# A change to a kernel

A Trainium2 kernel in raw Bass. Each change is traced through the code before it is run; then its result is given, and at the end why.

## The inputs

From the reference program:

~~~python
kernel_name = 'mk_gnn_resnorm_d1_gnn_r8_2c6a2f'
~~~

The reference program's inputs, by name, type and shape:

~~~text
x: float32 [6250, 128]
src: int32 [106250]
dst: int32 [106250]
edge_attr_128: float32 [106250, 128]
L0_gnn_W1_ni: float32 [128, 128]
L0_gnn_W1_nj: float32 [128, 128]
L0_gnn_W1_fij: float32 [128, 128]
L0_gnn_W1_node: float32 [128, 128]
L0_gnn_attn1: float32 [128]
L0_gnn_W2_ni: float32 [128, 128]
L0_gnn_W2_nj: float32 [128, 128]
L0_gnn_W2_fij: float32 [128, 128]
L0_gnn_W2_node: float32 [128, 128]
L0_gnn_attn2: float32 [128]
~~~

## The kernel

This version passes the check below. Parts that the changes do not touch are left out, as marked.

~~~python
import concourse.bass as bass
from concourse import mybir
from contextlib import ExitStack
N, E, D = 6250, 106250, 128
P = 128
TG = 4
GC = 8
GS = 4
WIN = 42
TC = TG * GC
W = TG * P
CH = -(-E // (TC * P))
NT = CH * TC
NG = CH * GC
NS = -(-(N + P) // W)
NP = NS * W
XB = 3
BIG = 1e38
SLOPE = 0.2
EPS = 1e-5
LAG = GC + 5
NB = 121
LEAD = 56
TAIL = 256
SORTED = "dst lies in [0, N], its padding at N"
class Layer:
    def __init__(self, sem, gathered, n, edges_in, proj, table, h1_out):
# ... lines 28 to 48 left out
        self.num_made = sem(f"num_made{n}")
        self.num_added = sem(f"num_added{n}")
        self.dve_step = sem(f"dve_step{n}")
        self.slab_in = sem(f"slab_in{n}")
# ... lines 53 to 69 left out
    def __init__(self, sem, name):
        self.high = sem(f"{name}_high")
        self.rest = sem(f"{name}_rest")
        self.middle = sem(f"{name}_middle")
        self.low = sem(f"{name}_low")
        self.stored = [sem(f"{name}_stored{q}") for q in range(4)]
class Steps:
    def __init__(self, eng, sem):
        self.eng, self.sem, self.base, self.k = eng, sem, 0, 0
    def __call__(self, ins):
        self.k += 1
        ins.then_inc(self.sem, 1)
        self.eng.wait_ge(self.sem, self.base + self.k)
def slab_at(k):
    if isinstance(k, int) and k == 0:
        return 0, (2 * NB - LEAD) // 2
    if isinstance(k, int) and k == CH - 1:
        return N - TAIL, TAIL // 2
    return k * (2 * NB) - LEAD, NB
def above(eng, sem, value):
    if not isinstance(value, int) or value > 0:
        eng.wait_ge(sem, value)
def program(nc, eT, xT, xrows, idxC, dstT, dstC, dst8, ends, w_fij1, w_ni1, w_nj1, w_node1, attn1,
            w_fij2, w_ni2, w_nj2, w_node2, attn2, out):
    f32, bf16, i32 = mybir.dt.float32, mybir.dt.bfloat16, mybir.dt.int32
    ALU, ACT = mybir.AluOpType, mybir.ActivationFunctionType
    PE_, DVE_, SP_ = mybir.EngineType.PE, mybir.EngineType.DVE, mybir.EngineType.SP
    proj = [nc.dram_tensor(f"proj{n}", [NP, 3 * D], bf16, kind="Internal").ap() for n in (1, 2)]
    x_table = nc.dram_tensor("x_table", [NP, 2 * D], f32, kind="Internal").ap()
    h0_table = nc.dram_tensor("h0_table", [NP, 2 * D], f32, kind="Internal").ap()
    h1T = nc.dram_tensor("h1T", [NG, P, W], f32, kind="Internal").ap()
    relrow = nc.dram_tensor("relrow", [NG, W], bf16, kind="Internal").ap()
    relrow_g = nc.dram_tensor("relrow_g", [NG, W], bf16, kind="Internal").ap()
    ctx = ExitStack()
    with ctx:
        def sb(name, shape, dt=f32):
            return ctx.enter_context(nc.sbuf_tensor(name, shape, dt))
        def pb(name):
            return ctx.enter_context(nc.psum_tensor(name, [P, W], f32))
        def sem(name):
            return ctx.enter_context(nc.semaphore(name))
        ident = sb("ident", [P, P])
        iota_row = sb("iota_row", [P, P])
        iota_col = sb("iota_col", [P, 1])
        iota_win = sb("iota_win", [P, 1])
        ones = sb("ones", [P, P])
        zero_row = sb("zero_row", [1, P], bf16)
        wts = sb("wts", [P, 8, P])
        attn = sb("attn", [P, 2])
        attn_at = sb("attn_at", [P, 2, 2 * TC - 1])
        FIJ, NI, NJ, NODE = 0, 1, 2, 3
        dst_rows = sb("dst_rows", [TC, P], i32)
        rel_col = sb("rel_col", [P, NT], bf16)
        fits = sb("fits", [1, 4], i32)
        span = sb("span", [1, NG])
        widest = sb("widest", [1, 1])
        base_row = sb("base_row", [1, NT], i32)
        group_row = sb("group_row", [1, NG], i32)
        part_row = sb("part_row", [1, NG], i32)
        cont = sb("cont", [1, NT + 1], bf16)
        keepA = sb("keepA", [1, NT + 1], bf16)
        keepE = sb("keepE", [1, NT + 1], bf16)
        penC = sb("penC", [1, NT + 1], bf16)
        penA = sb("penA", [1, NT + 1], bf16)
        penE = sb("penE", [1, NT + 1], bf16)
        edge_in = [sb(f"edge_in{g}", [P, W]) for g in range(GS)]
        window = [sb(f"window{g}", [P, 3 * TG, P], bf16) for g in range(GS)]
        rel_bc = [sb(f"rel_bc{g}", [P, W], bf16) for g in range(GS)]
        xsrc = [sb(f"xsrc{b}", [P, TC, 2 * P]) for b in range(XB)]
        idx_slot = [sb(f"idx_slot{b}", [P, TC], i32) for b in range(XB)]
        onehot = [sb(f"onehot{s}", [P, W], bf16) for s in range(2)]
        zc = [sb(f"zc{s}", [P, W]) for s in range(2)]
        h1 = [sb(f"h1_{s}", [P, W]) for s in range(GS)]
        fT = [sb(f"fT{s}", [P, W]) for s in range(2)]
        amat = [sb(f"amat{s}", [P, TG, P]) for s in range(2)]
        numT = sb("numT", [P, NP])
        score_sb = sb("score_sb", [TC, P])
        keep = sb("keep", [TC, P + 1])
        pen = sb("pen", [TC, P + 1])
        isF = sb("isF", [TC, P])
        isL = sb("isL", [TC, P])
        penF = sb("penF", [TC, P])
        penL = sb("penL", [TC, P])
        scanF = sb("scanF", [TC, P])
        scanB = sb("scanB", [TC, P])
        seg = sb("seg", [TC, P])
        aexp = sb("aexp", [TC, P])
        cd = sb("cd", [TC, 2])
        rowC = sb("rowC", [1, TC + 1])
        rowD = sb("rowD", [1, TC])
        sumC = sb("sumC", [1, TC + 1])
        sumD = sb("sumD", [1, TC])
        u1 = sb("u1", [1, TC])
        u2 = sb("u2", [1, TC])
        u3 = sb("u3", [1, TC])
        ecar = sb("ecar", [1, 2])
        cfac = sb("cfac", [1, 1])
        rcol = sb("rcol", [P, TC])
        wcol = sb("wcol", [P, TC + 1])
        relc = sb("relc", [P, TC])
        hx = sb("hx", [P, 2 * TAIL])
        hs, xslab = hx[:, 0:TAIL], hx[:, TAIL:2 * TAIL]
        nrows = sb("nrows", [P, 2, 2 * P])
        nparts = sb("nparts", [P, 2, 3, P], bf16)
        nrest = sb("nrest", [P, 2, P])
        flat2 = xsrc[2][:, :, :].rearrange("p b d -> p (b d)")
        slab = [flat2[:, q * W:(q + 1) * W] for q in range(4)]
        part_ni = [flat2[:, (4 + q) * W:(5 + q) * W].rearrange("p (b d) -> p b d", d=P) for q in range(4)]
        part = [flat2[:, 8 * W + q * (3 * W // 2):8 * W + (q + 1) * (3 * W // 2)].bitcast(bf16)
                .rearrange("p (b h d) -> p b h d", h=3, d=P) for q in range(4)]
        rest = amat
        xsT = [nrows[:, :, :].rearrange("p b d -> p (b d)"), hx[:, :]]
        ahead = sb("ahead", [1, CH])
        dst8_t = numT[0:NT // 8, 0:8 * P].bitcast(i32).rearrange("p (a e) -> p a e", e=P)
        rel8 = numT[0:NT // 8, 8 * P:12 * P].bitcast(bf16).rearrange("p (a e) -> p a e", e=P)
        rel8g = numT[0:NT // 8, 12 * P:16 * P].bitcast(bf16).rearrange("p (a w) -> p a w", w=W)
        last_row = numT[0:1, 16 * P:16 * P + NT].bitcast(i32)
        whole = numT[0:1, 24 * P:24 * P + NT + 1]
        dst_col = numT[:, 32 * P:32 * P + NT].bitcast(i32)
        base_all = numT[:, 40 * P:40 * P + NT].bitcast(i32)
        stats = sb("stats", [P, 2, 6])
        mv = sb("mv", [P, 2, 2])
        std = sb("std", [P, 2])
        rstd = sb("rstd", [P, 2])
        shift = sb("shift", [P, 2])
        bXT, bX2, bSC, bSM = pb("bXT"), pb("bX2"), pb("bSC"), pb("bSM")
        pair = [ctx.enter_context(nc.psum_tensor(f"pair{s}", [P, 2 * W], f32)) for s in range(2)]
        bZ = [p[:, 0:W] for p in pair]
        bAG = [p[:, W:2 * W] for p in pair]
        both = [p[:, :].rearrange("p (b h d) -> p b h d", h=2, d=P) for p in pair]
        END_F, END_B = bSM[0:1, 128:128 + TC], bSM[0:1, 160:160 + TC]
        CD = bSM[0:TC, 192:194]
        SEND_F, SEND_B = bSM[0:1, 224:224 + TC], bSM[0:1, 256:256 + TC]
        SCD = bSM[0:TC, 288:290]
        ACOL, TCOL, CCOL = bSM[:, 320:320 + TC], bSM[:, 352:352 + TC], bSM[:, 384:385]
        pe_passed, dve_passed, pool_passed = sem("pe_passed"), sem("dve_passed"), sem("pool_passed")
        sp_passed = sem("sp_passed")
        const_in = sem("const_in")
        idx_in = [sem(f"idx_in{b}") for b in range(XB)]
        graph_in = sem("graph_in")
        rel8_in = sem("rel8_in")
        const_made = sem("const_made")
        iota_made = sem("iota_made")
        rel8_made = sem("rel8_made")
        rel_stored = sem("rel_stored")
        fits_made = sem("fits_made")
        attn_made = sem("attn_made")
        rel_made = sem("rel_made")
        dve_pro = sem("dve_pro")
        gathered = [[sem(f"gathered{b}_{g}") for g in range(GC)] for b in range(XB)]
        L1 = Layer(sem, gathered, 1, eT, proj[0], x_table[0:N, :], h1T)
        L2 = Layer(sem, gathered, 2, h1T, proj[1], h0_table[0:N, :], None)
        four = lambda name: [sem(f"{name}{q}") for q in range(4)]
        p_in = four("p_in")
        p_made = sem("p_made")
        p_ni_copied = sem("p_ni_copied")
        p_ni_stored = four("p_ni_stored")
        x_copied = sem("x_copied")
        p_parts = Parts(sem, "p")
        pad_copied = sem("pad_copied")
        num_zero = sem("num_zero")
        block = ctx.enter_context(nc.Block())
        consts = [w_fij1, w_ni1, w_nj1, w_node1, w_fij2, w_ni2, w_nj2, w_node2]
        rows4 = lambda t, m: t[bass.ds(m * W, W), :].rearrange("(b p) d -> p b d", p=P)
        slot_uses = [(NS + 3 - q) // 4 for q in range(4)]
        def slabs(eng, body):
            for m in range(4):
                body(m, m % 2, m, 0)
            turns = NS // 4 - 1
            with eng.Fori(0, turns) as j:
                for q in range(4):
                    body(j * 4 + (4 + q), q % 2, q, j + 1)
            for m in range(4 + 4 * turns, NS):
                body(m, m % 2, m % 4, m // 4)
        def reached(m, first):
            return not isinstance(m, int) or m >= first
        def back(m, q, t, by):
            return m - by, (q - by) % 2, (q - by) % 4, t if q >= by else t - 1
        def act_parts(act, made, parts, table, m, q, t, lag):
            if reached(m, lag) and not (isinstance(m, int) and m >= NS + lag):
                k, s, u, w = back(m, q, t, lag)
                act.wait_ge(made, k + 1)
                above(act, parts.stored[u], w * 16)
                nc.scalar.copy(part[u][:, :, 0, :], both[s][:, :, 1, :]).then_inc(parts.high, 1)
            if reached(m, lag + 1) and not (isinstance(m, int) and m >= NS + lag + 1):
                k, s, u, w = back(m, q, t, lag + 1)
                act.wait_ge(parts.rest, k + 1)
                nc.scalar.copy(part[u][:, :, 1, :], rest[s][:, :, :]).then_inc(parts.middle, 1)
            if reached(m, lag + 2):
                k, s, u, w = back(m, q, t, lag + 2)
                act.wait_ge(parts.low, k + 1)
                act.dma_start(rows4(table, k), part[u].rearrange("p b h d -> p b (h d)")
                              ).then_inc(parts.stored[u], 16)
        def dve_parts(dve, parts, m, q, t, lag):
            if reached(m, lag) and not (isinstance(m, int) and m >= NS + lag):
                k, s, u, w = back(m, q, t, lag)
                above(dve, parts.low, k - 1)
                dve.wait_ge(parts.high, k + 1)
                nc.vector.tensor_tensor(rest[s][:, :, :], both[s][:, :, 1, :], part[u][:, :, 0, :], ALU.subtract
                                        ).then_inc(parts.rest, 1)
            if reached(m, lag + 1):
                k, s, u, w = back(m, q, t, lag + 1)
                dve.wait_ge(parts.middle, k + 1)
                nc.vector.tensor_tensor(part[u][:, :, 2, :], rest[s][:, :, :], part[u][:, :, 1, :], ALU.subtract
                                        ).then_inc(parts.low, 1)
        @block.sync
        def _(sp):
            sp.dma_start(idx_slot[0][:, :], idxC[0, :, :]).then_inc(idx_in[0], 16)
            sp.dma_start(dst8_t[:, :, :], dst8).then_inc(rel8_in, 16)
# ... lines 279 to 284 left out
            def slab_in(arrived, used):
                def body(m, s, q, t):
                    above(sp, used, m - 3)
                    sp.dma_start(slab[q], xT[:, bass.ds(m * W, W)]).then_inc(arrived[q], 16)
                return body
            def ni_out(m, q):
                sp.wait_ge(p_ni_copied, m + 1)
                sp.dma_start(rows4(x_table, m)[:, :, D:2 * D], part_ni[q]).then_inc(p_ni_stored[q], 16)
            slab_p = slab_in(p_in, p_made)
            def project(m, s, q, t):
                slab_p(m, s, q, t)
                if reached(m, 3):
                    ni_out(m - 3, (q - 3) % 4)
# ... lines 298 to 305 left out
            def slab_load(L, k):
                at, nb = slab_at(k)
                if L.n == 2 and isinstance(k, int) and k == 0:
                    sp.wait_ge(L1.h_made, CH)
                above(sp, L.h_made, k)
                sp.sem_inc(sp_passed, 1)
                sp.dma_start(xslab[:, 0:2 * nb], xT[:, bass.ds(at, 2 * nb)]).then_inc(L.slab_in, 16)
            def load_edges(L, n, q, narrow):
                sp.dma_start(edge_in[q][:, :], L.edges_in[bass.ds(n, 1), :, :].rearrange(
                    "o p w -> (o p) w")).then_inc(L.loaded[q], 16)
                sp.dma_start(rel_bc[q][:, :], (relrow_g if narrow else relrow)[bass.ds(n, 1), :].partition_broadcast(P)
                             ).then_inc(L.loaded[q], 16)
            def load_layer(L, narrow):
                def first_nodes(row, at, count, most):
                    _, first = nc.values_load_multi_w_load_instructions(
                        row[0:1, bass.ds(at, count)], engines=(SP_,), min_val=0, max_val=most,
                        skip_runtime_bounds_check_because=SORTED)
                    return first
# ... lines 324 to 357 left out
            def store_h1(L, n, q):
                sp.wait_ge(L.h1_made, n + 1)
                sp.dma_start(L.h1_out[bass.ds(n, 1), :, :].rearrange("o p w -> (o p) w"), h1[q][:, :]
                             ).then_inc(L.h1_stored[q], 16)
# ... lines 362 to 392 left out
            def either(L):
                with sp.If(fit == 1):
                    layer(L, True)
                with sp.Else():
                    layer(L, False)
# ... lines 398 to 407 left out
        def _(pool):
            nc.gpsimd.iota(iota_row[:, :], [[1, P]], base=0, channel_multiplier=0,
                           allow_small_or_imprecise_dtypes=True).then_inc(iota_made, 1)
            nc.gpsimd.iota(iota_col[:, :], [[0, 1]], base=0, channel_multiplier=1,
                           allow_small_or_imprecise_dtypes=True).then_inc(iota_made, 1)
            nc.gpsimd.memset(ones[:, :], 1.0).then_inc(iota_made, 1)
            nc.gpsimd.memset(zero_row[:, :], 0.0).then_inc(iota_made, 1)
            pool.wait_ge(iota_made, 4)
            nc.gpsimd.affine_select(out=ident[:, :], in_=ones[:, :], compare_op=ALU.is_equal, fill=0.0,
                                    base=0, pattern=[[-1, P]], channel_multiplier=1).then_inc(const_made, 1)
            def layer(L):
# ... lines 419 to 443 left out
                with pool.Fori(0, turns) as j:
                    for b in range(XB):
                        chunk(j * XB + (XB + b), b, True, j + 1)
                for c in range(XB + turns * XB, CH):
                    chunk(c, c % XB, True, c // XB)
            layer(L1)
            pool.wait_ge(L1.slab_stored, 16 * CH)
            layer(L2)
        @block.scalar
        def _(act):
            for k, w in enumerate(consts):
                act.dma_start(wts[:, k, :], w).then_inc(const_in, 16)
            act.dma_start(attn[:, 0:1], attn1).then_inc(const_in, 16)
            act.dma_start(attn[:, 1:2], attn2).then_inc(const_in, 16)
# ... lines 458 to 460 left out
            def project(m, s, q, t):
                act_parts(act, p_made, p_parts, proj[0], m, q, t, 0)
# ... lines 463 to 481 left out
            def slab_middle(L, k):
                at, nb = slab_at(k)
                act.wait_ge(L.rest, k + 1)
                nc.scalar.copy(nparts[0:nb, :, 1, :], nrest[0:nb, :, :]).then_inc(L.middle, 1)
            def slab_std(L, k):
                at, nb = slab_at(k)
                act.wait_ge(L.var_made, k + 1)
                nc.scalar.activation(std[0:nb, :], std[0:nb, :], ACT.Sqrt).then_inc(L.std_made, 1)
            def slab_out(L, k):
                at, nb = slab_at(k)
                act.wait_ge(L.norm_made, k + 1)
                above(act, L.slab_stored, k * 16)
                for b in range(2):
                    last = nc.scalar.activation(nrows[0:nb, b, 0:P], bX2[0:nb, b * P:b * P + P], ACT.Identity,
                                                bias=shift[0:nb, b:b + 1], scale=rstd[0:nb, b:b + 1])
                last.then_inc(L.out_made, 1)
            def slab_rows(L, k):
                at, nb = slab_at(k)
                act.wait_ge(L.ni_copied, k + 1)
                act.dma_start(h0_table[bass.ds(at, 2 * nb), :].rearrange("(b p) d -> p b d", p=nb),
                              nrows[0:nb, :, :]).then_inc(L.slab_stored, 16)
            def slab_store(L, k):
                at, nb = slab_at(k)
                rows = lambda t: t[bass.ds(at, 2 * nb), :].rearrange("(b p) d -> p b d", p=nb)
                if L.n == 2:
                    act.wait_ge(L.out_made, k + 1)
                    act.dma_start(rows(out), nrows[0:nb, :, 0:P]).then_inc(L.slab_stored, 16)
                    return
                if not (isinstance(k, int) and k == CH - 1):
                    slab_rows(L, k)
                act.wait_ge(L.low, k + 1)
                act.dma_start(rows(proj[1]), nparts[0:nb, :, :, :].rearrange("p b h d -> p b (h d)")
                              ).then_inc(L.proj_stored, 16)
            def layer(L, narrow):
# ... lines 516 to 536 left out
                def copy_rows(n, s):
                    act.wait_ge(L.xt_made, n + 1)
                    above(act, L.z_made, n - 1)
                    nc.scalar.copy(xsT[s][:, :], bXT[:, :]).then_inc(L.xt_copied, 1)
                def turn(c, front, soft):
                    for g in range(GC):
                        slot(c, g, front, soft)
                def whole_slab(k):
                    if L.n == 1:
                        slab_copies(L, k)
                        slab_middle(L, k)
                    else:
                        slab_std(L, k)
                        slab_out(L, k)
                    slab_store(L, k)
                if L.n == 1:
                    copy_rows(0, 0)
                for c in range(4):
                    turn(c, True, c >= 1)
                with act.Fori(4, CH - 1) as c:
                    turn(c, True, True)
                turn(CH - 1, True, True)
                turn(CH, False, True)
                turn(CH + 1, False, False)
                if not narrow:
                    whole_slab(0)
                    with act.Fori(1, CH - 1) as k:
                        whole_slab(k)
                whole_slab(CH - 1)
            act.wait_ge(fits_made, 1)
            fit = nc.scalar.value_load(fits[0:1, 0:1], min_val=0, max_val=1)
            def either(L):
                with act.If(fit == 1):
                    layer(L, True)
                with act.Else():
                    layer(L, False)
            either(L1)
            either(L2)
        @block.tensor
        def _(pe):
            mm, tp = nc.tensor.matmul, nc.tensor.transpose
            pe.wait_ge(const_made, 1)
            pe.wait_ge(const_in, 16 * 10)
            def project(m, s, q, t):
                pe.wait_ge(p_in[q], (t + 1) * 16)
                above(pe, p_parts.rest, m - 1)
                above(pe, p_ni_copied, m - 1)
                for b in range(TG):
                    last = mm(both[s][:, b, :, :], slab[q][:, b * P:b * P + P], wts[:, NI:NJ + 1, :],
                              start=True, stop=True)
                last.then_inc(p_made, 1)
            slabs(pe, project)
            def layer(L, narrow):
                ready = 48 if narrow else 96
                fij, ni = wts[:, (L.n - 1) * 4 + FIJ, :], wts[:, (L.n - 1) * 4 + NI, :]
                def transposed_rows(n):
                    b, g = n // GC, n % GC
                    pe.wait_ge(L.gathered[b][g], 16 * TG)
                    above(pe, L.xt_copied, n)
                    for i in range(TG):
                        last = tp(bXT[:, i * P:i * P + P], xsrc[b][:, g * TG + i, 0:P], ident[:, :])
                    last.then_inc(L.xt_made, 1)
                def z_sum(c, g, b, rounds):
                    x_only = L.n == 1 and isinstance(c, int) and c < 2
                    n, s, q = c * GC + g, g % 2, g % GS
                    above(pe, L.f_made if L.h1_out is None else L.h1_made, n - 1)
                    pe.wait_ge(L.loaded[q], (c * (GC // GS) + g // GS + 1) * ready)
                    mm(bZ[s][:, :], fij, edge_in[q][:, :], start=True, stop=False)
                    if x_only:
                        pe.wait_ge(L.xt_copied, n + 1)
                        mm(bZ[s][:, :], ni, xsT[s][:, :], start=False, stop=False)
                    else:
                        uses = rounds + (L.uses_before[b] + 1)
                        pe.wait_ge(L.gathered[b][g], uses * (16 * TG))
                        for i in range(TG):
                            mm(bZ[s][:, i * P:i * P + P], xsrc[b][:, g * TG + i, P:2 * P], ident[:, :],
                                      start=False, stop=False, is_transpose=True, skip_group_check=True)
                    pe.wait_ge(L.onehot_made, n + 1)
                    if narrow:
                        last = mm(bZ[s][:, :], window[q][:, 0, :], onehot[s][:, :], start=False, stop=True)
                    else:
                        for i in range(TG):
                            for part in range(3):
                                mm(bZ[s][:, i * P:i * P + P], window[q][:, 3 * i + part, :],
                                   onehot[s][:, i * P:i * P + P], start=False, stop=False, skip_group_check=True)
                        last = mm(bZ[s][:, :], zero_row[:, :], onehot[s][0:1, :], start=False, stop=True)
                    last.then_inc(L.z_made, 1)
                def scores(c, g):
                    n, s = c * GC + g, g % 2
                    pe.wait_ge(L.f_made, n + 1)
                    if g == 0:
                        above(pe, L.score_copied, c)
                    for i in range(TG):
                        t = g * TG + i
                        last = mm(bSC[0:TC, 0:P], attn_at[:, L.n - 1, TC - 1 - t:2 * TC - 1 - t],
                                  fT[s][:, i * P:i * P + P], start=t == 0, stop=t == TC - 1)
                    last.then_inc(L.score_made, 1)
                def partial(k, g, b):
                    n, s = k * GC + g, g % 2
                    pe.wait_ge(L.a_made, n + 1)
                    above(pe, L.num_added, n - 1)
                    for i in range(TG):
                        rows = xsrc[b][:, g * TG + i, 0:P]
                        if narrow:
                            last = mm(bAG[s][:, 0:WIN], rows, amat[s][:, i, 0:WIN],
                                      start=i == 0, stop=i == TG - 1)
                        else:
                            last = mm(bAG[s][:, i * P:i * P + P], rows, amat[s][:, i, :], start=True, stop=True)
                    last.then_inc(L.num_made, 1)
                def ends_to_row(k, step, f, b):
                    pe.wait_ge(L.soft_dve, k * 6 + step)
                    pe.sem_inc(pe_passed, 1)
                    tp(f, scanF[:, P - 1:P], ident[0:TC, 0:TC])
                    tp(b, scanB[:, 0:1], ident[0:TC, 0:TC]).then_inc(L.soft_pe, 1)
                def row_to_cols(k, step, cols, c_row, d_row):
                    pe.wait_ge(L.soft_dve, k * 6 + step)
                    pe.sem_inc(pe_passed, 1)
                    tp(cols[:, 0:1], c_row[0:1, 0:TC], ident[0:1, 0:1])
                    tp(cols[:, 1:2], d_row[0:1, 0:TC], ident[0:1, 0:1]).then_inc(L.soft_pe, 1)
                def weights_to_cols(k):
                    pe.wait_ge(L.soft_dve, k * 6 + 6)
                    pe.sem_inc(pe_passed, 1)
                    tp(ACOL, aexp[:, :], ident[0:TC, 0:TC])
                    tp(TCOL, seg[:, :], ident[0:TC, 0:TC])
                    mm(CCOL, ones[0:1, :], cfac[0:1, 0:1], start=True, stop=True).then_inc(L.soft_pe, 1)
                def slab_sum(k, added):
                    at, nb = slab_at(k)
                    pe.wait_ge(L.num_added, added)
                    if L.n == 1:
                        above(pe, L.rows_copied, k)
                    else:
                        above(pe, L.h_made, k)
                        if isinstance(k, int) and k == 0:
                            pe.wait_ge(L1.rows_copied, CH)
                    mm(bXT[:, 0:2 * nb], wts[:, (L.n - 1) * 4 + NODE, :], numT[:, bass.ds(at, 2 * nb)],
                       start=True, stop=True).then_inc(L.sum_made, 1)
                def slab_rest(k):
                    at, nb = slab_at(k)
                    block = lambda b: hs[:, b * nb:b * nb + nb]
                    pe.wait_ge(L.h_made, k + 1)
                    if L.n == 2:
                        if isinstance(k, int) and k == 0:
                            pe.wait_ge(L1.rest, CH)
                        above(pe, L.out_made, k)
                        for b in range(2):
                            last = tp(bX2[0:nb, b * P:b * P + P], block(b), ident[:, :])
                        last.then_inc(L.rows_made, 1)
                        return
                    for b in range(2):
                        last = tp(bXT[0:nb, b * P:b * P + P], block(b), ident[:, :])
                    last.then_inc(L.rows_made, 1)
                    above(pe, L.rest, k)
                    for b in range(2):
                        last = mm(bX2[0:nb, 2 * b * P:2 * (b + 1) * P], block(b), wts[:, 4 + NI:4 + NJ + 1, :],
                                  start=True, stop=True)
                    last.then_inc(L.proj_made, 1)
                def turn(c, b, rounds, front, soft):
                    for g in range(GC):
                        n = c * GC + g
                        if front:
                            z_sum(c, g, b, rounds)
                        if soft:
                            if g == 2:
                                row_to_cols(c - 1, 2, CD, rowC, rowD)
                            if g == 3:
                                ends_to_row(c - 1, 4, SEND_F, SEND_B)
                            if g == 4:
                                weights_to_cols(c - 1)
                        if g == 0:
                            if soft:
                                scores(c - 1, GC - 1)
                        elif front:
                            scores(c, g - 1)
                        if soft and g == 1:
                            ends_to_row(c - 1, 1, END_F, END_B)
                        if L.n == 1 and isinstance(c, int) and n < 2 * GC - 1:
                            transposed_rows(n + 1)
                        if narrow and not (isinstance(c, int) and not 2 <= c <= CH):
                            if g == 6:
                                slab_sum(c - 2, (c - 1) * GC)
                            if g == 7:
                                slab_rest(c - 2)
                        if not (isinstance(c, int) and not 0 <= n - LAG < NG):
                            late = g < LAG - GC
                            partial(c - 2 if late else c - 1, (g - LAG) % GC, (b - (2 if late else 1)) % XB)
                        if soft and g == 3:
                            row_to_cols(c - 1, 5, SCD, sumC, sumD)
                if L.n == 1:
                    transposed_rows(0)
                for c in range(XB):
                    turn(c, c, 0, True, c >= 1)
                turns = (CH - XB) // XB
                with pe.Fori(0, turns) as j:
                    for b in range(XB):
                        turn(j * XB + (XB + b), b, j + 1, True, True)
                for c in range(XB + turns * XB, CH + 2):
                    turn(c, c % XB, c // XB, c < CH, c <= CH)
# ... lines 734 to 744 left out
            def either(L):
                with pe.If(fit == 1):
                    layer(L, True)
                with pe.Else():
                    layer(L, False)
# ... lines 750 to 752 left out
        def _(dve):
# ... lines 754 to 769 left out
            dve.wait_ge(iota_made, 4)
            step(v.tensor_scalar(ahead[0:1, 0:CH - 1], iota_row[0:1, 1:CH], float(2 * NB), float(-LEAD), ALU.mult, ALU.add))
            step(v.tensor_tensor(ahead[0:1, 0:CH - 1], base_row[0:1, TC::TC], ahead[0:1, 0:CH - 1], ALU.subtract))
            step(v.tensor_reduce(ahead[0:1, CH - 1:CH], ahead[0:1, 0:CH - 1], mybir.AxisListType.X, ALU.min))
            step(v.tensor_scalar(ahead[0:1, CH - 1:CH], ahead[0:1, CH - 1:CH], -0.5, None, ALU.is_gt))
            v.tensor_scalar(fits[0:1, 0:1], widest[0:1, :], WIN - 0.5, ahead[0:1, CH - 1:CH], ALU.is_lt, ALU.mult
                            ).then_inc(fits_made, 1)
            v.memset(cont[:, :], 0.0)
# ... lines 778 to 783 left out
            step(v.tensor_tensor(keepE[0:1, :], cont[0:1, :], whole[0:1, :], ALU.mult))
            v.tensor_scalar(penC[0:1, :], cont[0:1, :], BIG, -BIG, ALU.mult, ALU.add)
            v.tensor_scalar(penA[0:1, :], keepA[0:1, :], BIG, -BIG, ALU.mult, ALU.add)
            step(v.tensor_scalar(penE[0:1, :], keepE[0:1, :], BIG, -BIG, ALU.mult, ALU.add))
            dve.wait_ge(iota_made, 4)
            thirds = amat[0][:, 0, 0:WIN]
            step(v.tensor_scalar(thirds, iota_row[:, 1:WIN + 1], 3.0, iota_col[:, 0:1], ALU.mult, ALU.is_le))
            step(v.tensor_reduce(iota_win[:, :], thirds, mybir.AxisListType.X, ALU.add))
            def project(m, s, q, t):
                if not isinstance(m, int) or m < NS:
                    dve.wait_ge(p_parts.high, m + 1)
                    above(dve, p_ni_stored[q], t * 16)
                    v.tensor_copy(part_ni[q], both[s][:, :, 0, :]).then_inc(p_ni_copied, 1)
                dve_parts(dve, p_parts, m, q, t, 0)
# ... lines 798 to 805 left out
            def layer(L, narrow):
# ... lines 807 to 813 left out
                v.memset(rowC[:, :], -BIG)
                v.memset(sumC[:, :], 0.0)
                v.memset(sumD[:, :], 0.0)
                step(v.memset(rowD[:, :], -BIG))
                def masks(k):
                    dve.wait_ge(L.dst_in, (k + 1) * 16)
                    d = dst_rows[:, :]
                    v.tensor_tensor(keep[:, 1:P], d[:, 1:P], d[:, 0:P - 1], ALU.is_equal)
                    v.tensor_tensor(isF[:, :], d, d[:, 0:1].broadcast_to((TC, P)), ALU.is_equal)
                    step(v.tensor_tensor(isL[:, :], d, d[:, P - 1:P].broadcast_to((TC, P)), ALU.is_equal))
                    v.tensor_scalar(pen[:, 1:P], keep[:, 1:P], BIG, -BIG, ALU.mult, ALU.add)
                    v.tensor_scalar(penF[:, :], isF[:, :], BIG, -BIG, ALU.mult, ALU.add)
                    step(v.tensor_scalar(penL[:, :], isL[:, :], BIG, -BIG, ALU.mult, ALU.add))
                def row_maxima(k):
                    dve.wait_ge(L.score_copied, k + 1)
                    v.tensor_tensor_scan(scanF[:, :], pen[:, 0:P], score_sb[:, :], -BIG, ALU.add, ALU.max)
                    step(v.tensor_tensor_scan(scanB[:, ::-1], pen[:, P:0:-1], score_sb[:, ::-1], -BIG, ALU.add, ALU.max))
                    v.tensor_tensor(seg[:, :], scanF[:, :], scanB[:, :], ALU.max).then_inc(L.soft_dve, 1)
                def chain(k, at, ends_f, ends_b, from_before, row, back, pa, pe_, pc, op0, op1, last):
                    dve.wait_ge(L.soft_pe, k * 5 + at - 1)
                    v.tensor_tensor(u1[0:1, :], ends_f, pc[0:1, bass.ds(k * TC + 1, TC)], op0)
                    if from_before is None:
                        v.tensor_copy(row[0:1, 0:1], row[0:1, TC:TC + 1])
                    else:
                        v.tensor_tensor(row[0:1, 0:1], row[0:1, TC:TC + 1], from_before, ALU.mult)
                    v.tensor_copy(u3[0:1, 0:TC - 1], pe_[0:1, bass.ds(k * TC + 1, TC - 1)])
                    step(v.tensor_tensor(u2[0:1, 0:TC - 1], ends_b[0:1, 1:TC], pc[0:1, bass.ds(k * TC + 1, TC - 1)],
                                         op0))
                    v.tensor_tensor_scan(row[0:1, 1:TC + 1], pa[0:1, bass.ds(k * TC + 1, TC)], u1[0:1, :],
                                         row[0:1, 0:1], op0, op1)
                    v.tensor_tensor_scan(back[0:1, TC - 2::-1], u3[0:1, TC - 2::-1],
                                         u2[0:1, TC - 2::-1], last, op0, op1).then_inc(L.soft_dve, 1)
                def subtract_maxima(k):
                    dve.wait_ge(L.soft_pe, k * 5 + 2)
                    dve.wait_ge(L.soft_dve, k * 6 + 2)
                    step(v.tensor_copy(cd[:, :], CD))
                    step(v.scalar_tensor_tensor(seg[:, :], penF[:, :], cd[:, 0:1], seg[:, :], ALU.add, ALU.max))
                    step(v.scalar_tensor_tensor(seg[:, :], penL[:, :], cd[:, 1:2], seg[:, :], ALU.add, ALU.max))
                    step(v.tensor_tensor(ecar[0:1, 0:1], rowC[0:1, 0:1], seg[0:1, 0:1], ALU.subtract))
                    v.tensor_tensor(seg[:, :], score_sb[:, :], seg[:, :], ALU.subtract).then_inc(L.soft_dve, 1)
                def row_sums(k):
                    dve.wait_ge(L.soft_act, k + 1)
                    v.tensor_tensor_scan(scanF[:, :], keep[:, 0:P], aexp[:, :], 0.0, ALU.mult, ALU.add)
                    step(v.tensor_tensor_scan(scanB[:, ::-1], keep[:, P:0:-1], aexp[:, ::-1], 0.0, ALU.mult, ALU.add))
                    step(v.tensor_tensor(seg[:, :], scanF[:, :], aexp[:, :], ALU.subtract))
                    v.tensor_tensor(seg[:, :], seg[:, :], scanB[:, :], ALU.add).then_inc(L.soft_dve, 1)
                def normalise(k):
                    dve.wait_ge(L.soft_pe, k * 5 + 4)
                    dve.wait_ge(L.soft_dve, k * 6 + 5)
                    step(v.tensor_copy(cd[:, :], SCD))
                    step(v.scalar_tensor_tensor(seg[:, :], isF[:, :], cd[:, 0:1], seg[:, :], ALU.mult, ALU.add))
                    step(v.scalar_tensor_tensor(seg[:, :], isL[:, :], cd[:, 1:2], seg[:, :], ALU.mult, ALU.add))
                    step(v.reciprocal(cfac[0:1, 0:1], seg[0:1, 0:1]))
                    v.tensor_tensor(cfac[0:1, 0:1], sumC[0:1, 0:1], cfac[0:1, 0:1], ALU.mult
                                    ).then_inc(L.soft_dve, 1)
                def weight_cols(k):
                    above(dve, L.a_made, k * GC)
                    dve.wait_ge(L.soft_pe, k * 5 + 5)
                    v.tensor_copy(relc[:, :], rel_col[:, bass.ds(k * TC, TC)])
                    v.tensor_copy(wcol[:, TC:TC + 1], CCOL)
                    step(v.reciprocal(rcol[:, :], TCOL))
                    step(v.tensor_tensor(wcol[:, 0:TC], ACOL, rcol[:, :], ALU.mult))
                def rescale(base):
                    col = numT[:, bass.ds(base, 1)]
                    step(v.tensor_scalar(col, col, wcol[:, TC:TC + 1], None, ALU.mult))
                def weighted_onehot(n, g):
                    s = g % 2
                    width = WIN if narrow else P
                    above(dve, L.num_made, n - 1)
                    for i in range(TG):
                        t = g * TG + i
                        last = v.tensor_scalar(amat[s][:, i, 0:width], iota_row[:, 0:width], relc[:, t:t + 1],
                                               wcol[:, t:t + 1], ALU.is_equal, ALU.mult)
                    last.then_inc(L.a_made, 1)
                def add_sums(n, s, node=None):
                    nodes = [node] if narrow else first_nodes(base_row, n * TG, TG)
                    dve.wait_ge(L.num_made, n + 1)
                    for i, node in enumerate(nodes):
                        w = WIN if narrow else P
                        win = numT[:, bass.ds(node, w)]
                        ins = v.tensor_tensor(win, win, bAG[s][:, i * P:i * P + w], ALU.add)
                        if i < len(nodes) - 1:
                            step(ins)
                        else:
                            ins.then_inc(L.num_added, 1)
                            dve.wait_ge(L.num_added, n + 1)
                def first_nodes(row, at, count):
                    _, vals = nc.values_load_multi_w_load_instructions(
                        row[0:1, bass.ds(at, count)], engines=(DVE_,), min_val=0, max_val=N,
                        skip_runtime_bounds_check_because=SORTED)
                    return vals
                def one_hot(c, g):
                    n, s, q = c * GC + g, g % 2, g % GS
                    dve.wait_ge(L.loaded[q], (c * (GC // GS) + g // GS + 1) * ready)
                    above(dve, L.z_made, n - 1)
                    v.tensor_scalar(onehot[s][:, :], rel_bc[q][:, :], (iota_win if narrow else iota_col)[:, 0:1], None,
                                    ALU.is_equal).then_inc(L.onehot_made, 1)
                def slab_h(k):
                    at, nb = slab_at(k)
                    dve.wait_ge(L.slab_in, (k + 1) * 16)
                    dve.wait_ge(L.sum_made, k + 1)
                    above(dve, L.proj_made if one else L.rows_made, k)
                    if one:
                        ins = v.scalar_tensor_tensor(hs[:, 0:2 * nb], bXT[:, 0:2 * nb], 0.0, xslab[:, 0:2 * nb],
                                                     ALU.max, ALU.add)
                    else:
                        ins = v.scalar_tensor_tensor(hs[:, 0:2 * nb], xslab[:, 0:2 * nb], 2.0, bXT[:, 0:2 * nb],
                                                     ALU.mult, ALU.add)
                    ins.then_inc(L.h_made, 1)
                def slab_rest(k):
                    at, nb = slab_at(k)
                    if one:
                        above(dve, L.low, k)
                        dve.wait_ge(L.high, k + 1)
                        v.tensor_tensor(nrest[0:nb, :, :],
                                        bX2[0:nb, :].rearrange("p (b h d) -> p b h d", h=2, d=P)[:, :, 1, :],
                                        nparts[0:nb, :, 0, :], ALU.subtract).then_inc(L.rest, 1)
                        return
                    dve.wait_ge(L.rows_made, k + 1)
                    for b in range(2):
                        last = v.bn_stats(stats[0:nb, b, :], bX2[0:nb, b * P:b * P + P])
                    step(last)
                    dve.sem_inc(dve_passed, 1)
                    for b in range(2):
                        last = v.bn_aggr(mv[0:nb, b, :], stats[0:nb, b, :])
                    step(last)
                    v.tensor_scalar(std[0:nb, :], mv[0:nb, :, 1], EPS, None, ALU.add).then_inc(L.var_made, 1)
                def slab_shift(k):
                    at, nb = slab_at(k)
                    above(dve, L.out_made, k)
                    dve.wait_ge(L.std_made, k + 1)
                    step(v.reciprocal(rstd[0:nb, :], std[0:nb, :]))
                    v.scalar_tensor_tensor(shift[0:nb, :], mv[0:nb, :, 0], -1.0, rstd[0:nb, :], ALU.mult, ALU.mult
                                           ).then_inc(L.norm_made, 1)
                def slab_low(k):
                    at, nb = slab_at(k)
                    dve.wait_ge(L.middle, k + 1)
                    v.tensor_tensor(nparts[0:nb, :, 2, :], nrest[0:nb, :, :], nparts[0:nb, :, 1, :], ALU.subtract
                                    ).then_inc(L.low, 1)
                def turn(c, front, soft):
                    fixed = isinstance(c, int)
                    due = lambda n: not fixed or 0 <= n < NG
                    begin = c * GC - LAG - 1
                    if fixed and not due(begin):
                        skip = min(GC, max(0, -begin))
                    else:
                        skip = 0
                    count = min(GC - skip, NG - begin - skip) if fixed else GC
                    nodes = [None] * GC
                    if narrow and count > 0:
                        nodes = [None] * skip + list(first_nodes(group_row, begin + skip, count)) + [None] * GC
                    elif not narrow and due(c * GC - GC):
                        nodes = [None] * (GC - 2) + list(first_nodes(group_row, c * GC - GC, 1)) + [None]
                    for g in range(GC):
                        n, s, q = c * GC + g, g % 2, g % GS
                        if front and not (fixed and n == NG - 1):
                            one_hot(c, g + 1)
                        if soft:
                            if g == 2:
                                subtract_maxima(c - 1)
                            if g == 3:
                                dve.wait_ge(L.soft_dve, (c - 1) * 6 + 4)
                                chain(c - 1, 4, SEND_F, SEND_B, ecar[0:1, 1:2], sumC, sumD, keepA, keepE, cont,
                                      ALU.mult, ALU.add, 0.0)
                            if g == 4:
                                weight_cols(c - 1)
# ... lines 980 to 985 left out
                        if front:
# ... lines 987 to 989 left out
                            if one:
                                above(dve, L.h1_stored[q], (c * (GC // GS) + g // GS) * 16)
                                v.scalar_tensor_tensor(h1[q][:, :], bZ[s][:, :], 0.0, edge_in[q][:, :],
                                                       ALU.max, ALU.add).then_inc(L.h1_made, 1)
                        if soft:
                            if g == 0:
                                row_maxima(c - 1)
                            if g == 1:
                                dve.wait_ge(L.soft_dve, (c - 1) * 6 + 1)
                                chain(c - 1, 2, END_F, END_B, None, rowC, rowD, penA, penE, penC,
                                      ALU.add, ALU.max, -BIG)
                            if g == 2:
                                row_sums(c - 1)
# ... lines 1003 to 1013 left out
                def whole_slab(k):
                    slab_h(k)
                    slab_rest(k)
                    slab_low(k) if one else slab_shift(k)
# ... lines 1018 to 1022 left out
                for c in range(4):
                    turn(c, True, c >= 1)
                start, step.k = step.k, 0
                with dve.Fori(0, CH - 5) as j:
                    step.base = j * STEPS[narrow, L.n] + start
                    turn(j + 4, True, True)
                assert step.k == STEPS[narrow, L.n], step.k
                step.base, step.k = 0, start + (CH - 5) * STEPS[narrow, L.n]
                turn(CH - 1, True, True)
                turn(CH, False, True)
                turn(CH + 1, False, False)
                if not narrow:
# ... lines 1035 to 1043 left out
            def either(L):
                with dve.If(fit == 1):
                    layer(L, True)
                with dve.Else():
                    layer(L, False)
            either(L1)
            either(L2)
STEPS = {(True, 1): 18, (True, 2): 21, (False, 1): 42, (False, 2): 42}
def kernel(**inputs):
# ... lines 1053 to 1081 left out
    args = {n: nc.dram_tensor(n, a.shape, _mybir.dt.from_np(a.dtype), kind="ExternalInput").ap()
            for n, a in arrays.items()}
    out = nc.dram_tensor("out", (N, D), _mybir.dt.from_np(x.dtype), kind="ExternalOutput").ap()
# ... lines 1085 to 1088 left out
~~~

## The check

Each version is built for the chip and then run in the instruction-level simulator with its race detector on. The run must end, and the outputs must be finite and agree with the reference within bounds. A version can fail by a data race, a semaphore race, a deadlock, NaN or inf, wrong values, a read of memory that it has not written, or a refusal by the build. The simulator fills memory that was never written with NaN and refuses most reads of bytes that still belong to an earlier tile.

## Change 1, to the kernel above

~~~diff
--- before.py
+++ after.py
@@ -195,7 +195,8 @@
         bXT, bX2, bSC, bSM = pb("bXT"), pb("bX2"), pb("bSC"), pb("bSM")
         pair = [ctx.enter_context(nc.psum_tensor(f"pair{s}", [P, 2 * W], f32)) for s in range(2)]
         bZ = [p[:, 0:W] for p in pair]
-        bAG = [p[:, W:2 * W] for p in pair]
+        wAG = [p[:, W:2 * W] for p in pair]
+        nAG = [bSM[:, 400:400 + WIN], bSM[:, 448:448 + WIN]]
         both = [p[:, :].rearrange("p (b h d) -> p b h d", h=2, d=P) for p in pair]
         END_F, END_B = bSM[0:1, 128:128 + TC], bSM[0:1, 160:160 + TC]
         CD = bSM[0:TC, 192:194]
@@ -638,10 +639,10 @@
                     for i in range(TG):
                         rows = xsrc[b][:, g * TG + i, 0:P]
                         if narrow:
-                            last = mm(bAG[s][:, 0:WIN], rows, amat[s][:, i, 0:WIN],
+                            last = mm(nAG[s], rows, amat[s][:, i, 0:WIN],
                                       start=i == 0, stop=i == TG - 1)
                         else:
-                            last = mm(bAG[s][:, i * P:i * P + P], rows, amat[s][:, i, :], start=True, stop=True)
+                            last = mm(wAG[s][:, i * P:i * P + P], rows, amat[s][:, i, :], start=True, stop=True)
                     last.then_inc(L.num_made, 1)
                 def ends_to_row(k, step, f, b):
                     pe.wait_ge(L.soft_dve, k * 6 + step)
@@ -891,7 +892,7 @@
                     for i, node in enumerate(nodes):
                         w = WIN if narrow else P
                         win = numT[:, bass.ds(node, w)]
-                        ins = v.tensor_tensor(win, win, bAG[s][:, i * P:i * P + w], ALU.add)
+                        ins = v.tensor_tensor(win, win, nAG[s] if narrow else wAG[s][:, i * P:i * P + w], ALU.add)
                         if i < len(nodes) - 1:
                             step(ins)
                         else:
~~~

### Trace

1. The diff, hunk by hunk.
 - Allocation: `bAG` becomes `wAG` (same columns W:2W of each `pair`). New `nAG` is two [128, 42] views of `bSM`, columns 400:442 and 448:490.
 - `partial`: the narrow branch accumulates into `nAG[s]`; the wide branch writes `wAG[s]`.
 - `add_sums`: DVE reads `nAG[s]` when narrow, otherwise `wAG[s]`. No semaphore or wait changes.

2. Shapes and columns. `bSM` is [128, 512] f32, 2048 bytes per partition: one bank. The last new byte is 490*4 = 1960, inside it. Old views end at `CCOL`, column 384, so no bytes overlap. The matmul output is [128, 42] f32 with K = 128; the DVE add takes `win` from SBUF and one PSUM input. Both are legal, and no allocation grows.

3. Does `start` break a sum? `start=i == 0` clears bits over the whole bank, but the four matmuls of one `partial` are consecutive on PE, with no other `bSM` write between them. The Trainium skill says the clear removes bits and not data, so a finished `nAG[0]` survives a start in `nAG[1]`. Values close.

4. Old bank placement. Each `pair` tensor is 4096 bytes per partition, two banks: `bZ[s]` in one, `bAG[s]` in the other. The two parities therefore sat in different banks, and neither shared with `bSM`. Now both parities and every softmax view share one bank, and `partial` writes all 128 partitions, hence every quadrant. The Trainium skill states that a TensorE write and a VectorE read in the same bank and quadrant collide even at disjoint columns, so ordering must hold per bank.

5. Are the existing `bSM` reads ordered against `partial`? Take turn c, g = 4. PE issues `weights_to_cols(c - 1)`, `scores(c, 3)`, then `partial` with n - LAG = 8c + 4 - 13 = 8c - 9. Its waits are `pe.wait_ge(L.a_made, n + 1)`, value 8c - 8, and `above(pe, L.num_added, n - 1)`, value 8c - 10.
 DVE in the same slot runs `weight_cols(c - 1)`. That first waits `above(dve, L.a_made, k * GC)`, value 8(c - 1) = 8c - 8, then `soft_pe` at 5k + 5, and then reads `CCOL`, `TCOL` and `ACOL` from `bSM`.
 The `a_made` value that releases `partial(8c-9)` is thus already required before these reads begin. `num_added` 8c - 10 covers sums through 8c - 11, which precede this slot by the `nodes` numbering.

6. Could `scores(c, 3)` order it? It waits `f_made` at 8c + 4, which concerns feature slot 8c + 3. Its one-hot was issued by `one_hot(c, g + 1)` at g = 2, before `weight_cols`, and the wait names none of the `weight_cols` reads. The ACT lines in `slot` are left out. On the printed lines nothing makes PE wait for the `ACOL` read. With c = 4: `partial(23)` needs `a_made` 24 and `num_added` 22, while `weight_cols(3)` needs `a_made` 24 and `soft_pe` 20. Both then touch `bSM`, one writing and the other reading.

7. Are the two parities ordered with each other? `partial(n)` requires only sums through n - 2, so `add_sums(n-1)` may still be reading `nAG[(n-1)%2]`. The call placing `add_sums` is left out, but `begin = c * GC - LAG - 1` gives sum 8c - 10 for g = 4. By step 5 `weighted_onehot(8c-9)` is finished before `weight_cols` reads, and the printed top of that slot has no add before it. So with c = 4 `add_sums(22)` reads `nAG[0]` while `partial(23)`, needing `num_added` 22 (sums 0 to 21), may write `nAG[1]`. Separate banks made this double buffering safe; one bank does not.

8. Is the narrow branch the one run? It is taken when `fit == 1`, from `widest` below 41.5 and the `ahead` test. With 106250 edges over 6250 nodes, 512 sorted edges average about 30 nodes, so narrow is plausible, though the data are not shown. The wide branch is merely renamed and would be unaffected.

9. Other places. The printed uses of `bAG` are all renamed. Wait counts are unchanged, so no new deadlock or semaphore race appears. First reads of `nAG` follow `num_made`, so nothing unwritten is read.

10. Weighing. The foremost fault is the unordered use of the `bSM` bank: PE `partial` against DVE `weight_cols`, and against `add_sums` of the other parity. It recurs in every middle turn of the narrow path. The race detector is expected to report a PSUM bank conflict; the remaining chance of passing lies in the wide path or an unseen ordering.

Verdict before the run: it fails with a data race (chance of passing: 7 in 100).

### Result

The version failed with a data race.

~~~text
PsumBankConflict: PSUM bank conflict (core 0): DVE READ(bSM) and the earlier PE WRITE(bSM) both use PSUM bank 3, partitions 0-31, and nothing orders them: the earlier instruction is PE instruction #233 and engine DVE is only synchronized with PE instructions through #221.
Prior Instruction I-11465 :  PE Matmult wait:S[a_made1]>=2 out=[dt.float32@bSM_set+448:[[512, 128], [1, 42]]] in=[dt.float32@amat1_set:[[512, 128], [1, 42]], dt.float32@xsrc0_set+1024:[[8192, 128], [1, 128]]] start_tensor_calc=True stop_tensor_calc=False tile_size=(128, 128) tile_position=(0, 0) 
Current Instruction I-20227 : DVE TensorTensor wait:S[num_made1]>=1 out=[dt.float32@numT_set:R[DVE_tmp_20210][[6656, 128], [1, 42]]] in=[dt.float32@numT_set:R[DVE_tmp_20210][[6656, 128], [1, 42]], dt.float32@bSM_set+400:[[512, 128], [1, 42]]] op=AluOpType.add  update:S[num_added1]++1
~~~

## Trying a fix

Step 7 names it: partial(1) writes nAG[1] at column 448 after a_made1 2, while add_sums(0) reads nAG[0] at 400 after num_made1 1. PE must await sum n - 1. The END_F/END_B transposes and their read in chain lack bank order too; they belong after partial.

~~~diff
--- before.py
+++ after.py
@@ -636,5 +636,5 @@
                     n, s = k * GC + g, g % 2
                     pe.wait_ge(L.a_made, n + 1)
-                    above(pe, L.num_added, n - 1)
+                    above(pe, L.num_added, n if narrow else n - 1)
                     for i in range(TG):
                         rows = xsrc[b][:, g * TG + i, 0:P]
@@ -709,6 +709,4 @@
                         elif front:
                             scores(c, g - 1)
-                        if soft and g == 1:
-                            ends_to_row(c - 1, 1, END_F, END_B)
                         if L.n == 1 and isinstance(c, int) and n < 2 * GC - 1:
                             transposed_rows(n + 1)
@@ -721,4 +719,6 @@
                             late = g < LAG - GC
                             partial(c - 2 if late else c - 1, (g - LAG) % GC, (b - (2 if late else 1)) % XB)
+                        if soft and g == 1:
+                            ends_to_row(c - 1, 1, END_F, END_B)
                         if soft and g == 3:
                             row_to_cols(c - 1, 5, SCD, sumC, sumD)
~~~

Each narrow partial now follows the preceding sum, and the moved transposes follow that partial, so chain's wait on soft_pe covers both. The other softmax reads stand before a sum or follow an awaited transpose. The risk is deadlock: the message shows add_sums(0) synchronized only through the previous partial, so it likely stands before the late softmax reads. That placement permits progress, but it rests on left-out lines. Chance of passing: 83 in 100.

The patched version passed the check.

The run confirms that the three hunks together pass; it was not run on a chip. The patch cures the fault: partial(n) waits for sum n - 1. That gives up the overlap of a narrow partial with the other parity's sum. The moved END_F/END_B hunk was not tested alone, and it also moves these transposes in the wide branch, which this run did not take. The forecast's place for `add_sums` was a guess.

## Why change 1 failed

Conflicts between two engines count by bank and quadrant, so where two buffers share a bank and a quadrant, each write to one must be ordered with another engine's reads of the other buffer, before or after them, whatever their columns. Before the change each `pair` gave its parity a bank of its own, apart from `bSM`.

A chip would be exposed too: the Trainium skill's PSUM page says a TensorE write and a VectorE read in one bank and quadrant at once raise `PSUM_COLLISION` and give wrong read data, even at disjoint columns.

The trace in hindsight. The forecast was right, and step 7 decided it.

Step 10 put the `weight_cols` pair of steps 5 and 6 first. That pair was not reported, which does not refute it: the message names one pair, from turn 1, and `weight_cols` first meets an unordered `partial` at g = 4 in turn 2, with `partial(7)`. The patched version keeps the sums in `bSM` and makes `partial(7)` wait for sum 6, which likely stands after `weight_cols` in that slot; the line that places it is left out.

The trace did not name the END_F/END_B transposes at g = 1, which share the bank with the same sums. Step 8's doubt is settled: the 42-column operands show the narrow branch ran.

To carry over. When double-buffered PSUM views are moved, check that the two buffers still lie in different banks or quadrants, or that each PE write to one is ordered with the other's reads: a wait that frees a buffer two steps later does not order the other buffer's reader, and conflicts count by bank and quadrant, not by column.
